# A change to a kernel

A Trainium2 kernel in raw Bass. Each change is traced through the code before it is run; then its result is given, and at the end why.

## The inputs

From the reference program:

~~~python
kernel_name = 'mk_xattn_ffn_d1_seqx_r4_282c24'
~~~

The reference program's inputs, by name, type and shape:

~~~text
x: float32 [32, 256, 256]
ctx_1024: float32 [32, 120, 256]
L0_xattn_Wq: float32 [256, 256]
L0_xattn_Wk: float32 [256, 256]
L0_xattn_Wv: float32 [256, 256]
L0_xattn_Wp: float32 [256, 256]
L0_xattn_bp: float32 [256]
L0_ffn_norm_weight: float32 [256]
L0_ffn_router_weight: float32 [16, 256]
L0_ffn_router_bias: float32 [16]
L0_ffn_fc1_weight: float32 [16, 1024, 256]
L0_ffn_fc1_bias: float32 [16, 1024]
L0_ffn_fc2_weight: float32 [16, 256, 1024]
L0_ffn_fc2_bias: float32 [16, 256]
~~~

## The kernel

This version passes the check below. Parts that the changes do not touch are left out, as marked.

~~~python
import concourse.bass as bass
from concourse import mybir
from contextlib import ExitStack
FP32 = mybir.dt.float32
FP32R = mybir.dt.float32r
BF16 = mybir.dt.bfloat16
FP16 = mybir.dt.float16
I32 = mybir.dt.int32
U32 = mybir.dt.uint32
ALU = mybir.AluOpType
ACT = mybir.ActivationFunctionType
AX = mybir.AxisListType
P = 128
B, S, D = 32, 256, 256
M = 120
H, DH = 16, 16
KD = D // P
TB = S // P
N = B * S
NT = N // P
E = 16
F = 1024
KF = F // P
CAP = N // E
NC = 8
CT = N // NC
TC = NT // NC
GT = CAP // P
GROUPS = ((0, 2), (2, 4), (4, 8), (8, 12), (12, 16))
SA, SB = 32, 16
EPS = 1e-5
SCALE = DH ** -0.5
HP = P // 2
HN, HALVES, HE = 4, 2, 2
MAX_ROW = 3
NQ = TB * HN
NCONST = 7
GMAX = float(CAP) - 0.5
ROUNDS = 8
CLOCK = (24, 8)
ALONE = 2
HT = CT // 2
SMAX = GMAX - NC * HT / 2
# ... lines 44 to 49 stand in the diff
    halves = [XG[u][:, :, :].rearrange("p g d -> p (g d)")[:, HT * v:HT * (v + 1)] for u in range(2) for v in range(2)]
    return logits, columns, halves[0], halves[1], halves[2:4]
def attention_phase(nc, ctx, sem, bank, ident, L, search_tiles, search_consts, x, ctxT, wq, wk, wv, wp, bp, nw, rw, rb, out, xn_table):
    def sb(name, shape, dt):
        return ctx.enter_context(nc.sbuf_tensor(name, shape, dt))
    def pair(name, shape, dt):
        return [sb(f"{name}{u}", shape, dt) for u in range(2)]
    wq_sb, wk_sb, wv_sb, wp_sb = (sb(n, [P, KD, D], FP32) for n in ("wq_sb", "wk_sb", "wv_sb", "wp_sb"))
    bp_sb = sb("bp_sb", [P, D], FP32)
    nw_sb = sb("nw_sb", [P, KD], FP32)
    rw_sb = sb("rw_sb", [P, KD, E], FP32)
    rb_sb = sb("rb_sb", [P, E], FP32)
    minus_half = sb("minus_half", [P, TB], FP32)
    warm = sb("warm", [P, 1], FP32)
    no_max = sb("no_max", [H, S], FP32)
    ones = sb("ones", [HALVES, H * M], FP32)
    X = pair("X", [P, TB, D], FP32)
    XB = pair("XB", [P, TB, D], FP32)
    CTX = pair("CTX", [P, KD, M], FP32)
    bn1, mv1, rstd1 = pair("bn1", [P, TB, 6], FP32), pair("mv1", [P, TB, 2], FP32), pair("rstd1", [P, TB], FP32)
    ve1 = pair("ve1", [P, TB], FP32)
    XN = pair("XN", [P, TB, D], FP32)
    XNT = pair("XNT", [P, KD, S], FP32)
    QH, QL = sb("QH", [P, HE, S], FP32R), sb("QL", [P, HE, S], FP32R)
    KH, KL = sb("KH", [P, HALVES, HE, M], FP32R), sb("KL", [P, HALVES, HE, M], FP32R)
    QX = pair("QX", [P, HN * HE, S], FP32R)
    KX = pair("KX", [P, HN, HALVES, HE, M], FP32R)
    VA = pair("VA", [P, H, DH, 2], FP32)
    NM = pair("NM", [P, TB, H], FP32)
    NMT = sb("NMT", [H, S], FP32R)
    PT = pair("PT", [P, H, S], FP32)
    PVS = sb("PVS", [P, 2, 2 * S], FP32)
    OC, RC, RR = (sb(n, [P, KD, S], FP32) for n in ("OC", "RC", "RR"))
    OT = pair("OT", [P, KD, S], FP32)
    X1 = pair("X1", [P, TB, D], FP32)
    bn2, mv2, rstd2 = pair("bn2", [P, TB, 6], FP32), pair("mv2", [P, TB, 2], FP32), pair("rstd2", [P, TB], FP32)
    ve2 = pair("ve2", [P, TB], FP32)
    XN2 = pair("XN2", [P, TB, D], FP32)
    XN2T = pair("XN2T", [P, KD, S], FP32)
    LT, LPF, odd, _, (not_sign, even) = search_views(search_tiles)
    LP, mx = LPF.rearrange("p (j q) -> p j q", j=TC), search_tiles[3]
    EARLY = TC - TB
    smax_bank = bank[0:2]
    logits_t = bank[0:2]
    def score_bank(b, n):
        return bank[0:2] if known(b) and b == B - 1 and n % 2 else bank[2:4]
    pv_bank = [bank[4], bank[6]]
    value_bank, proj_bank = bank[4], bank[4]
    xn_bank, max_bank, logit_bank = bank[5], bank[5], bank[5]
    key_bank = bank[6]
    query_bank, xn2_bank = bank[7], bank[7]
    wk_loaded, w_loaded = sem("wk_loaded"), sem("w_loaded")
    x_loaded = [sem(f"x_loaded{u}") for u in range(2)]
    ctx_loaded = [sem(f"ctx_loaded{u}") for u in range(2)]
    x1_stored = [sem(f"x1_stored{u}") for u in range(2)]
    xn2_stored = [sem(f"xn2_stored{u}") for u in range(2)]
    qx_moved = [sem(f"qx_moved{u}") for u in range(2)]
    kx_moved = [sem(f"kx_moved{u}") for u in range(2)]
    max_moved = [sem(f"max_moved{u}") for u in range(2)]
    ones_moved = sem("ones_moved")
    oc_moved, rc_moved = sem("oc_moved"), sem("rc_moved")
    pool_const, dve_const, search_const = sem("pool_const"), sem("dve_const"), sem("search_const")
    stats1_a, stats1_ready = sem("stats1_a"), sem("stats1_ready")
    ve1_ready, rstd1_ready = sem("ve1_ready"), sem("rstd1_ready")
    xn_ready, xb_ready = sem("xn_ready"), sem("xb_ready")
    xnT_done, xnT_ready = sem("xnT_done"), sem("xnT_ready")
    q_done, qh_ready, ql_ready = sem("q_done"), sem("qh_ready"), sem("ql_ready")
    k_done, kh_ready, kl_ready = sem("k_done"), sem("kh_ready"), sem("kl_ready")
    v_done, va_ready = sem("v_done"), sem("va_ready")
    smax_done, max_ready = sem("smax_done"), sem("max_ready")
    nmT_done, nmT_ready = sem("nmT_done"), sem("nmT_ready")
    score_done, exp_ready = sem("score_done"), sem("exp_ready")
    pv_done, pvs0_ready, pvs1_ready = sem("pv_done"), sem("pvs0_ready"), sem("pvs1_ready")
    rr_ready, oT_ready = sem("rr_ready"), sem("oT_ready")
    proj_done, x1_ready = sem("proj_done"), sem("x1_ready")
    stats2_a, stats2_ready = sem("stats2_a"), sem("stats2_ready")
    ve2_ready, rstd2_ready = sem("ve2_ready"), sem("rstd2_ready")
    xn2_ready = sem("xn2_ready")
    xn2T_done, xn2T_ready = sem("xn2T_done"), sem("xn2T_ready")
    logit_done, logit_ready = sem("logit_done"), sem("logit_ready")
# ... lines 130 to 545 left out
    def _(pe):
        pe.wait_ge(pool_const, 2)
        pe.wait_ge(wk_loaded, 16)
        def step(i, c):
# ... lines 550 to 692 left out
            def keep_clock(times):
                for _ in range(times):
                    pe.matmul(bank[3][:, 0:HALVES * M], QX[0][:, 0, 0:P], KX[0][:, 0, :, 0, :], start=True, stop=True)
# ... lines 696 to 710 left out
            if last == 3:
                keep_clock(CLOCK[1])
# ... lines 713 to 729 left out
            if last == 1:
                keep_clock(CLOCK[0])
# ... lines 732 to 766 left out
def routed_phase(nc, ctx, sem, bank, ident, L, search_tiles, search_consts, slot_table, first_ranks, xn_table, w1T, b1, w2T, b2, nw, out):
# ... lines 768 to 775 left out
    W1, W2 = sb("W1", [P, KD, F], FP32), sb("W2", [P, KF, D], FP32)
    W1H, W1L = sb("W1H", [P, KD, F], FP32R), sb("W1L", [P, KD, F], FP32R)
    W2H, W2L = sb("W2H", [P, KF, D], FP32R), sb("W2L", [P, KF, D], FP32R)
    B1, NW = sb("B1", [P, E * KF], FP32), sb("NW", [P, KD], FP32)
# ... lines 780 to 791 left out
    before = sb("before", [P, GT, P], FP16)
# ... lines 793 to 802 left out
    HH, HL = pair("HH", [P, KF, CAP], FP32R), pair("HL", [P, KF, CAP], FP32R)
# ... lines 804 to 806 left out
    cand, missed, both = (sb(n, [P, 1], U32) for n in ("cand", "missed", "both"))
# ... lines 808 to 848 left out
    w1_loaded, w2_loaded, c_loaded = sem("w1_loaded"), sem("w2_loaded"), sem("c_loaded")
    w1h_ready, w1l_ready, w2h_ready, w2l_ready = (sem(n) for n in ("w1h_ready", "w1l_ready", "w2h_ready", "w2l_ready"))
    b2_loaded = [sem(f"b2_loaded{u}") for u in range(2)]
    gathered = [sem(f"gathered{u}") for u in range(2)]
    first_ranked = [sem(f"first_ranked{u}") for u in range(2)]
    first_gated = [sem(f"first_gated{u}") for u in range(2)]
    ranked = [sem(f"ranked{u}") for u in range(2)]
    rank_consts, spread_ready, ends_done, ends_ready = (sem(n) for n in ("rank_consts", "spread_ready", "ends_done", "ends_ready"))
# ... lines 857 to 862 left out
    h_done, hf_ready, hh_ready, hl_ready = sem("h_done"), sem("hf_ready"), sem("hh_ready"), sem("hl_ready")
# ... lines 864 to 869 left out
    def _(sp):
# ... lines 871 to 884 left out
        sp.dma_start(NW[:, :], nw).then_inc(c_loaded, 16)
        sp.dma_start(B1[:, :], b1).then_inc(c_loaded, 16)
# ... lines 887 to 895 left out
        rows = table_rows.rearrange("p j s q -> p (j s q)")
        for e in (2, 0, 1, 3):
            sp.dma_start(slot_table.rearrange("(e c j) w -> e c (j w)", e=E, c=NC)[e], rows[e:P:E, :]).then_inc(early_stored, 16)
        for c in range(NC):
            sp.dma_start(slot_table.rearrange("(e c j) w -> c e (j w)", e=E, c=NC)[c, 4:E, :], rows[E * c + 4:E * (c + 1), :]) \
                .then_inc(slot_stored, 16)
        sp.wait_ge(early_stored, 64)
        sp.wait_ge(slot_stored, 16 * NC)
        sp.wait_ge(gathered[1], 16 * GT)
        load_1(2)
        with sp.Fori(1, E // 2 - 1) as i:
            for u in range(2):
                load_1(2 * i + (u + 1))
                load_2(2 * i + u)
                load_b(2 * i + u, u)
        load_1(E - 1)
        load_2(E - 2)
        load_b(E - 2, 0)
        load_2(E - 1)
        load_b(E - 1, 1)
    @block.gpsimd
    def _(pool):
        def lookup(dst, table, rows, done, gs=range(GT)):
            for g in gs:
                pool.indirect_dma_start(out=dst[:, g, :], out_offset=None, in_=table,
                                        in_offset=bass.IndirectOffsetOnAxis(ap=rows[:, g:g + 1], axis=0)).then_inc(done, 16)
        def ranks(i, u):
            e = 2 * i + u
            pool.wait_ge(ri_ready, e - 1)
            pool.sem_inc(pool_passed, 1)
            lookup(RK[u], slot_table, RI[u], ranked[u])
        def gather(i, u):
            e = 2 * i + u
            pool.wait_ge(idx_ready, e + 1)
            pool.wait_ge(xt_done, e - 1)
            pool.sem_inc(pool_passed, 1)
            lookup(XG[u], xn_table, II[u], gathered[u])
        def add_up(i, u, first):
            e = 2 * i + u
            pool.wait_ge(c_ready, e + 1)
            if not first:
                pool.wait_ge(added, 16 * GT * e)
            pool.sem_inc(pool_passed, 1)
            for g in range(GT):
                pool.indirect_dma_start(out=out, in_=C[u][:, g, :], in_offset=None, compute_op=ALU.add,
                                        out_offset=bass.IndirectOffsetOnAxis(ap=IO[u][:, g:g + 1], axis=0)) \
                    .then_inc(added, 16)
        pool.tensor_scalar(minus_half_e[:, :], same_e16[:, :], -0.5, 0.0, ALU.mult, ALU.add).then_inc(weights_ready, 1)
        pool.iota(s_col[:, :], pattern=[[1, GT]], base=0, channel_multiplier=GT,
                  allow_small_or_imprecise_dtypes=True).then_inc(rank_consts, 1)
        pool.iota(first_row[:, :, :], pattern=[[0, 1], [NT, E]], base=0, channel_multiplier=0,
                  allow_small_or_imprecise_dtypes=True).then_inc(rank_consts, 1)
        pool.iota(p_row[:, :], pattern=[[1, P]], base=0, channel_multiplier=0,
                  allow_small_or_imprecise_dtypes=True).then_inc(rank_consts, 1)
        pool.memset(row_of[:, E:E + 2, :], 0).then_inc(rank_consts, 1)
        pool.memset(ones16[:, :], 1.0).then_inc(rank_consts, 1)
        pool.tensor_tensor(expl, L[:, :, :], mx[:, :, :].to_broadcast([P, NT, E]), ALU.subtract).then_inc(lx_ready, 1)
        pool.wait_ge(ex_ready, 1)
        sum_experts(pool, tree, expl, sum_ready)
        pool.wait_ge(w1h_ready, 2)
        pool.tensor_tensor(W1L[:, :, :], W1[:, :, :], W1H[:, :, :].bitcast(FP32), ALU.subtract).then_inc(w1l_ready, 2)
        pool.wait_ge(w2h_ready, 1)
        pool.tensor_tensor(W2L[:, :, :], W2[:, :, :], W2H[:, :, :].bitcast(FP32), ALU.subtract).then_inc(w2l_ready, 1)
        pool.wait_ge(w1h_ready, 4)
        for k in range(KD):
            pool.tensor_tensor(W1_1[:, 1, k, :, :], W1[:, k, :].rearrange("p (f c) -> p f c", c=P),
                               W1_1[:, 0, k, :, :].bitcast(FP32), ALU.subtract).then_inc(w1l_ready, 1)
        pool.wait_ge(first_stored, 16 * FE)
        pool.wait_ge(row_ready, 1)
        def landed(done, count):
            pool.wait_ge(done, 16 * GT * count)
        lookup(FR[0], first_ranks, row_of[:, 0, :], first_ranked[0])
        lookup(FR[1], first_ranks, row_of[:, 1, :], first_ranked[1], range(GT // 2))
        pool.wait_ge(idx_ready, 1)
        lookup(XG[0], xn_table, II[0], gathered[0])
        lookup(FR[1], first_ranks, row_of[:, 1, :], first_ranked[1], range(GT // 2, GT))
        pool.wait_ge(idx_ready, 2)
        lookup(XG[1], xn_table, II[1], gathered[1])
        pool.wait_ge(early_stored, 64)
        pool.wait_ge(probs_ready, 1)
# ... lines 976 to 993 stand in the diff
        gather(2, 0)
        landed(gathered[0], 3)
        ranks(3, 0)
        add_up(0, 1, False)
        landed(added, 2)
        gather(2, 1)
        with pool.Fori(2, E // 2 - 2) as i:
            ranks(i + 1, 1)
            add_up(i - 1, 0, False)
            gather(i + 1, 0)
            ranks(i + 2, 0)
            add_up(i - 1, 1, False)
            gather(i + 1, 1)
        ranks(E // 2 - 1, 1)
        add_up(E // 2 - 3, 0, False)
        gather(E // 2 - 1, 0)
        add_up(E // 2 - 3, 1, False)
        gather(E // 2 - 1, 1)
        add_up(E // 2 - 2, 0, False)
        add_up(E // 2 - 2, 1, False)
        add_up(E // 2 - 1, 0, False)
        for g in range(GT):
            pool.wait_ge(last_c, g + 1)
            if g == 0:
                pool.wait_ge(added, 16 * GT * (E - 1))
            pool.indirect_dma_start(out=out, in_=C[1][:, g, :], in_offset=None, compute_op=ALU.add,
                                    out_offset=bass.IndirectOffsetOnAxis(ap=IO[1][:, g:g + 1], axis=0)).then_inc(added, 16)
        pool.wait_ge(added, 16 * GT * E)
    @block.vector
    def _(dve):
        n = [0]
        def then(ins):
            n[0] += 1
            ins.then_inc(step_dve, 1)
            dve.wait_ge(step_dve, n[0])
        def decide(turn, r, alone=False):
            m = 3 * ROUNDS * turn + (BASE + 3 * r)
            own = slice(0 if alone else HT, CT)
            dve.tensor_scalar(junk[:, own], LT[:, own], cand[:, :].bitcast(FP32), None, ALU.is_ge, ALU.add,
                              accum_out=count16[:, :]).then_inc(count_ready, 1)
            dve.tensor_scalar(bit[(r + 1) % 2][:, :], bit[r % 2][:, :], 1, None, ALU.logical_shift_right) \
                .then_inc(bit_ready, 1)
            dve.wait_ge(bit_ready, ROUNDS * turn + (r + 2))
            dve.tensor_scalar(both[:, :], cand[:, :], bit[(r + 1) % 2][:, :], None, ALU.bitwise_xor).then_inc(step_dve, 1)
            dve.wait_ge(total_done, ROUNDS * turn + (r + 2))
            dve.tensor_scalar(missed[:, :], cnt_bank[:, 0:1], GMAX if alone else SMAX, bit[r % 2][:, :], ALU.is_lt, ALU.mult) \
                .then_inc(step_dve, 1)
            dve.wait_ge(step_dve, m + 2)
            dve.tensor_scalar(cand[:, :], both[:, :], missed[:, :], None, ALU.bitwise_xor).then_inc(step_dve, 1)
            dve.wait_ge(step_dve, m + 3)
        dve.tensor_scalar(junk, LT, 0.0, None, ALU.is_ge, ALU.add, accum_out=count16[:, :]).then_inc(count_ready, 1)
        dve.memset(bit[0][:, :], 1 << 30).then_inc(bit_ready, 1)
        dve.wait_ge(total_done, 1)
        then(dve.tensor_scalar(missed_i[:, :], cnt_bank[:, 0:1], GMAX, None, ALU.is_lt))
        then(dve.tensor_scalar(cand_i[:, :], missed_i[:, :], 31, 31, ALU.logical_shift_left, ALU.arith_shift_right))
        dve.wait_ge(bit_ready, 1)
        then(dve.tensor_scalar(cand[:, :], cand_i[:, :].bitcast(U32), bit[0][:, :], None, ALU.bitwise_xor))
        assert n[0] == BASE
        for r in range(30 % ROUNDS):
            decide(0, r, r < ALONE)
        with dve.Fori(0, 30 // ROUNDS) as turn:
            for r in range(30 % ROUNDS, 30 % ROUNDS + ROUNDS):
                decide(turn, r)
        decide(0, 30, True)
        n[0] = BASE + 3 * 31
        thr = cand[:, :].bitcast(FP32)
        dve.tensor_scalar(gt, LT, thr, None, ALU.is_gt, ALU.add, accum_out=counts[:, 0:1]).then_inc(step_dve, 1)
        dve.tensor_scalar(eq, LT, thr, None, ALU.is_equal, ALU.add, accum_out=counts[:, 1:2]).then_inc(step_dve, 1)
        n[0] += 2
        dve.wait_ge(step_dve, n[0])
        dve.sem_inc(count_ready, 1)
        then(dve.tensor_tensor_scan(gt_count, gt, zero_row[:, :], zero_row[:, 0:1], ALU.add, ALU.add))
        dve.wait_ge(total_done, 33)
        then(dve.tensor_copy(need[:, 0:4], cnt_bank[:, 0:4]))
        dve.tensor_scalar(need[:, 4:5], need[:, 2:3], need[:, 0:1], float(CAP), ALU.subtract, ALU.add).then_inc(need_ready, 1)
        dve.tensor_tensor(need[:, 5:6], need[:, 2:3], need[:, 3:4], ALU.add).then_inc(need_ready, 1)
        dve.wait_ge(need_ready, 2)
        then(dve.tensor_tensor_scan(eq_count, eq, zero_row[:, :], need[:, 5:6], ALU.add, ALU.add))
        dve.scalar_tensor_tensor(prefix, eq_count, need[:, 4:5], gt_count, ALU.min, ALU.add).then_inc(prefix_ready, 1)
        def spread_of(lo, hi):
# ... lines 1074 to 1133 left out
        def find_first(u):
            dve.wait_ge(first_ranked[u], 16 * GT)
            count(u, FR, first_place, range(GT))
            dve.wait_ge(place_ready, u + 1)
            numbers(u, u, first_place)
        def pick_first(u):
            dve.wait_ge(first_gated[u], 16 * GT)
            pick(u, u, first_rows[u], first_place)
        def find(i, u, r):
            if r == 0:
                dve.wait_ge(ranked[u], 16 * GT * i)
                dve.sem_inc(dve_passed, 1)
            count(u, RK, place, (r,))
            if r == GT - 1:
                dve.wait_ge(gathered[u], 16 * GT * i)
                dve.wait_ge(place_ready, 2 * i + u + 1)
                numbers(2 * i + u, u, place)
        def find_gates(i, u):
            e = 2 * i + u
            dve.wait_ge(ranked[u], 16 * GT * i)
            dve.sem_inc(dve_passed, 1)
            pick(e, u, RK[u], place)
            if not isinstance(e, int) or e + 2 < E:
                dve.wait_ge(gate_found, e + 1)
                next_rows(e, u)
        def split_1(e, half):
            fs = slice(F // 2 * half, F // 2 * (half + 1))
            dve.wait_ge(w1h_ready, 2 * e + half + 1)
            dve.wait_ge(h_done, KF * e - KF // 2 * (1 - half))
            dve.tensor_tensor(W1L[:, :, fs], W1[:, :, fs], W1H[:, :, fs].bitcast(FP32), ALU.subtract).then_inc(w1l_ready, 1)
        def split_2(e):
            dve.wait_ge(w2h_ready, e + 1)
            dve.wait_ge(y_done, e)
            dve.tensor_tensor(W2L[:, :, :], W2[:, :, :], W2H[:, :, :].bitcast(FP32), ALU.subtract).then_inc(w2l_ready, 1)
        def columns(i, u):
            e = 2 * i + u
            dve.wait_ge(xt_done, e + 1)
            for k in range(KD):
                ins = dve.tensor_scalar(XTH[u][:, k, :], xt_bank[k][:, :], NW[:, k:k + 1], None, ALU.mult)
            ins.then_inc(xth_ready, 1)
            dve.wait_ge(xth_ready, e + 1)
            for k in range(KD):
                ins = dve.scalar_tensor_tensor(XTL[u][:, k, :], xt_bank[k][:, :], NW[:, k:k + 1],
                                               XTH[u][:, k, :].bitcast(FP32), ALU.mult, ALU.subtract)
            ins.then_inc(xt_ready, 1)
        def low(i, u, f):
            e = 2 * i + u
            dve.wait_ge(hh_ready, KF * e + (f + 1))
            dve.tensor_tensor(HL[u][:, f, :], HF[f % 4], HH[u][:, f, :].bitcast(FP32), ALU.subtract).then_inc(hl_ready, 1)
        def hidden(i, u):
            e = 2 * i + u
            for f in range(KF):
                if f >= KF - GT and (not isinstance(e, int) or e + 2 < E):
                    find(i + 1, u, f - (KF - GT))
                low(i, u, f)
        def contributions(i, u, first=False):
            e = 2 * i + u
            if not first:
                dve.wait_ge(added, 16 * GT * (e - 1))
            if not first or u:
                dve.wait_ge(c_ready, e)
            dve.wait_ge(gate_found, e + 1)
            dve.tensor_copy(GK[u][:, :], all_gates[:, bass.ds(e, 1), :].rearrange("p o g -> p (o g)")).then_inc(gk_ready, 1)
            dve.wait_ge(idx_ready, e + 1)
            dve.tensor_copy(IO[u][:, :], out_row[:, bass.ds(e, 1), :].rearrange("p o g -> p (o g)"))
            dve.wait_ge(y_done, e + 1)
            dve.wait_ge(b2_loaded[u], 16 * (i + 1))
            for j in range(2):
                ins = dve.tensor_tensor(Y0[:, 2 * j:2 * j + 2, :], y_bank[j][:, :].rearrange("p (g d) -> p g d", d=D),
                                        B2[u][:, :].rearrange("p (o d) -> p o d", o=1).to_broadcast([P, 2, D]), ALU.add)
            ins.then_inc(y0_ready, 1)
            dve.wait_ge(y0_ready, e + 2)
            dve.wait_ge(gk_ready, e + 1)
            for g in range(GT):
                ins = dve.tensor_scalar(C[u][:, g, :], Y0[:, g, :], GK[u][:, g:g + 1], None, ALU.mult)
            ins.then_inc(c_ready, 1)
        def turn(i, u):
            e = 2 * i + u
            split_1(e, 0)
            split_1(e, 1)
            columns(i, u)
            find_gates(i + u, 1 - u)
            contributions(i - 1, u, False)
            split_2(e - 1)
            hidden(i, u)
        dve.wait_ge(rank_consts, 5)
        dve.wait_ge(prefix_ready, 1)
        then(dve.tensor_copy(tails[:, 0:TC, 0], prefix[:, P - 1:CT:P]))
        spread_of(0, 2)
        dve.wait_ge(ends_done, 1)
        ends_of(0, 2, first_ends_bank[:, 0:2 * NT])
        dve.wait_ge(ends_ready, 1)
        tiles(0)
        then(dve.tensor_scalar(need[:, 6:7], need[:, 5:6], need[:, 4:5], None, ALU.min))
        dve.tensor_tensor(chosen[:, 0:1], prefix[:, 0:1], need[:, 6:7], ALU.subtract)
        dve.tensor_tensor(chosen[:, 1:CT], prefix[:, 1:CT], prefix[:, 0:CT - 1], ALU.subtract).then_inc(chosen_ready, 1)
        spread_of(2, E)
        dve.wait_ge(sum_ready, 4)
        dve.reciprocal(rsm, tree[3]).then_inc(rsm_ready, 1)
        dve.wait_ge(rsm_ready, 1)
        dve.tensor_tensor(probs[:, :, :], expl, rsm.to_broadcast([P, NT, E]), ALU.mult).then_inc(probs_ready, 1)
        find_first(0)
        gate_values()
# ... lines 1237 to 1250 stand in the diff
            if f == 2:
# ... lines 1252 to 1274 stand in the diff
        columns(1, 1)
        find_gates(2, 0)
        contributions(0, 1, True)
        split_2(2)
        hidden(1, 1)
        tiles(4)
        with dve.Fori(2, E // 2 - 1) as i:
            turn(i, 0)
            turn(i, 1)
        turn(E // 2 - 1, 0)
        split_1(E - 1, 0)
        split_1(E - 1, 1)
        columns(E // 2 - 1, 1)
        contributions(E // 2 - 2, 1)
        split_2(E - 2)
        for f in range(KF):
            if f == 2:
                contributions(E // 2 - 1, 0)
                split_2(E - 1)
            low(E // 2 - 1, 1, f)
        dve.wait_ge(added, 16 * GT * (E - 2))
        dve.wait_ge(c_ready, E - 1)
        dve.wait_ge(idx_ready, E)
        dve.tensor_copy(IO[1][:, :], out_row[:, E - 1, :])
        dve.wait_ge(gate_found, E)
        dve.tensor_copy(GK[1][:, :], all_gates[:, E - 1, :]).then_inc(gk_ready, 1)
        dve.wait_ge(gk_ready, E)
        dve.wait_ge(b2_loaded[1], 16 * (E // 2))
        for g in range(GT):
            dve.wait_ge(last_done, g + 1)
            dve.tensor_tensor(Y0[:, g, :], last_bank[g][:, 0:D], B2[1][:, :], ALU.add).then_inc(last_ready, 1)
            dve.wait_ge(last_ready, g + 1)
            dve.tensor_scalar(C[1][:, g, :], Y0[:, g, :], GK[1][:, g:g + 1], None, ALU.mult).then_inc(last_c, 1)
    @block.scalar
    def _(act):
        def split_1(e, half):
            fs = slice(F // 2 * half, F // 2 * (half + 1))
            act.wait_ge(w1_loaded, 16 * (e + 1))
            act.wait_ge(h_done, KF * e - KF // 2 * (1 - half))
            act.activation(W1H[:, :, fs], W1[:, :, fs], ACT.Copy).then_inc(w1h_ready, 1)
        def split_2(e):
            act.wait_ge(w2_loaded, 16 * (e + 1))
            act.wait_ge(y_done, e)
            act.activation(W2H[:, :, :], W2[:, :, :], ACT.Copy).then_inc(w2h_ready, 1)
        def gelu(i, u, f):
            e = 2 * i + u
            act.wait_ge(h_done, KF * e + (f + 1))
            if not isinstance(e, int) or e > 0 or f >= 4:
                act.wait_ge(hl_ready, KF * e + (f - 3))
            act.activation(HF[f % 4], h_bank[f % 4][:, :], ACT.Gelu, bias=B1[:, bass.ds(KF * e + f, 1)]).then_inc(hf_ready, 1)
        def high(i, u, f):
            e = 2 * i + u
            act.wait_ge(hf_ready, KF * e + (f + 1))
            act.activation(HH[u][:, f, :], HF[f % 4], ACT.Copy).then_inc(hh_ready, 1)
        def hidden(i, u, first=False):
            e = 2 * i + u
            for f in range(KF):
                gelu(i, u, f)
                if f == 0 and not first:
                    act.wait_ge(y_done, e - 1)
                if f:
                    high(i, u, f - 1)
            high(i, u, KF - 1)
        act.wait_ge(lx_ready, 1)
        act.activation(expl, expl, ACT.Exp).then_inc(ex_ready, 1)
        def signs(r):
            act.wait_ge(step_dve, BASE + 3 * r)
            with nc.allow_low_precision(reason="a whole number of at most 512"):
                act.activation(sign_of, odd, ACT.Sign, bias=cand[:, :].bitcast(FP32), scale=-1.0, accum_out=sign16[:, :]) \
                    .then_inc(signs_ready, 1)
        for r in range(ALONE, 30):
            signs(r)
            if FIRST_W1 <= r < FIRST_W1 + 4:
                k, half = (r - FIRST_W1) // 2, (r - FIRST_W1) % 2
                w = slice(F // 2 * half, F // 2 * (half + 1))
                if r == FIRST_W1:
                    act.wait_ge(w1_loaded, 16)
                ins = act.activation(W1H[:, k, w], W1[:, k, w], ACT.Copy)
                if half:
                    ins.then_inc(w1h_ready, 1)
# ... lines 1355 to 1361 left out
            if SECOND_W1 <= r < SECOND_W1 + 4:
                k, half = (r - SECOND_W1) // 2, (r - SECOND_W1) % 2
                fs = slice(KF // 2 * half, KF // 2 * (half + 1))
# ... lines 1365 to 1369 left out
        act.wait_ge(c_loaded, 32)
# ... lines 1371 to 1379 left out
        hidden(0, 0, True)
        hidden(0, 1, True)
        with act.Fori(1, E // 2 - 1) as i:
            for u in range(2):
                split_1(2 * i + u, 0)
                split_1(2 * i + u, 1)
                split_2(2 * i + (u - 1))
                hidden(i, u)
        split_1(E - 2, 0)
        split_1(E - 2, 1)
        split_2(E - 3)
        hidden(E // 2 - 1, 0)
        split_1(E - 1, 0)
        split_1(E - 1, 1)
        split_2(E - 2)
        for f in range(KF):
            if f == 2:
                high(E // 2 - 1, 1, f - 1)
                split_2(E - 1)
# ... lines 1399 to 1403 left out
        high(E // 2 - 1, 1, KF - 1)
    @block.tensor
    def _(pe):
        def total(turn, r, alone=False):
            pe.wait_ge(count_ready, ROUNDS * turn + (r + 1))
            ins = pe.matmul(cnt_bank[:, 0:1], same_e16[:, :], count16[:, :], start=True, stop=alone)
            if not alone:
                pe.wait_ge(signs_ready, ROUNDS * turn + (r - ALONE))
                ins = pe.matmul(cnt_bank[:, 0:1], minus_half_e[:, :], sign16[:, :], start=False, stop=True)
            ins.then_inc(total_done, 1)
        pe.wait_ge(weights_ready, 1)
        for r in range(31 % ROUNDS):
            total(0, r, r <= ALONE)
        with pe.Fori(0, 31 // ROUNDS) as turn:
            for r in range(31 % ROUNDS, 31 % ROUNDS + ROUNDS):
                total(turn, r)
        total(0, 31, True)
        pe.wait_ge(count_ready, 33)
        pe.matmul(cnt_bank[:, 0:2], same_e[:, :], counts[:, :], start=True, stop=True)
        pe.matmul(cnt_bank[:, 2:4], same_e_below[:, :], counts[:, :], start=True, stop=True).then_inc(total_done, 1)
        def columns(i, u, first=False):
            e = 2 * i + u
            pe.wait_ge(gathered[u], 16 * GT * (i + 1))
            if not first:
                pe.wait_ge(xt_ready, e)
            for k in range(KD):
                for g in range(GT):
                    ins = pe.transpose(xt_bank[k][:, g * P:(g + 1) * P], XG[u][:, g, k * P:(k + 1) * P], ident[:, :])
            ins.then_inc(xt_done, 1)
        def three(o, wh, wl, xh, xl, first, last):
            pe.matmul(o, wh, xh, start=first, stop=False)
            pe.matmul(o, wh, xl, start=False, stop=False)
            return pe.matmul(o, wl, xh, start=False, stop=last)
        def product(i, u, f, high, low, first=False):
            e = 2 * i + u
            if not first or f >= 4:
                pe.wait_ge(hf_ready, KF * e + (f - 3))
            for k in range(KD):
                ins = three(h_bank[f % 4][:, :], high[k], low[k], XTH[u][:, k, :], XTL[u][:, k, :], k == 0, k == KD - 1)
            ins.then_inc(h_done, 1)
        def up(i, u, fs, first=False):
            e = 2 * i + u
            for f in fs:
                w = slice(f * P, (f + 1) * P)
                if f == 0:
                    pe.wait_ge(xt_ready, e + 1)
                if f % (KF // 2) == 0:
                    pe.wait_ge(w1l_ready, 2 * e + 2 * f // KF + 1)
                product(i, u, f, [W1H[:, k, w] for k in range(KD)], [W1L[:, k, w] for k in range(KD)], first)
        def up_1():
            pe.wait_ge(xt_ready, 2)
            pe.wait_ge(w1l_ready, 4)
            for f in range(KF):
                product(0, 1, f, [HH[1][:, f, k * P:(k + 1) * P] for k in range(KD)],
                        [HH[1][:, f, (KD + k) * P:(KD + k + 1) * P] for k in range(KD)])
        def down_block(o, u, g, f):
            w = slice(g * P, (g + 1) * P)
            return three(o, HH[u][:, f, w], HL[u][:, f, w], W2H[:, f, :], W2L[:, f, :], f == 0, f == KF - 1)
        def down(i, u, between=None):
            e = 2 * i + u
            pe.wait_ge(y0_ready, e + 1)
            pe.wait_ge(w2l_ready, e + 1)
            pe.wait_ge(hl_ready, KF * (e + 1))
            for g in range(GT):
                if g == GT // 2 and between:
                    columns(*between)
                for f in range(KF):
                    ins = down_block(y_bank[g // 2][:, (g % 2) * D:(g % 2 + 1) * D], u, g, f)
            ins.then_inc(y_done, 1)
        def keep_clock(times):
            for _ in range(times):
                pe.matmul(first_ends_bank[:, :], ones16[:, :], spread[:, 8:16, :, :].rearrange("p e c j -> p (e c j)"), start=True, stop=True)
        pe.wait_ge(rank_consts, 5)
        pe.wait_ge(spread_ready, 1)
        pe.matmul(first_ends_bank[:, 0:2 * NT], ones16[:, :], spread[:, 0:2, :, :].rearrange("p e c j -> p (e c j)"),
                  start=True, stop=True).then_inc(ends_done, 1)
        pe.wait_ge(chosen_ready, 1)
        for j in range(TC):
            ins = pe.transpose(taken_bank[j // 4][:, P * (j % 4):P * (j % 4 + 1)], chosen[:, P * j:P * (j + 1)], ident[:, :])
        ins.then_inc(taken_done, 1)
        pe.wait_ge(spread_ready, 2)
        pe.matmul(ends_bank[0][:, 0:6 * NT], ones16[:, :], spread[:, 2:8, :, :].rearrange("p e c j -> p (e c j)"),
# ... lines 1486 to 1498 stand in the diff
        up_1()
        with pe.Fori(0, E // 2 - 2) as i:
            for u in range(2):
                down(i, u, (i + 1, u))
                up(i + 1, u, range(KF))
        down(E // 2 - 2, 0, (E // 2 - 1, 0))
        up(E // 2 - 1, 0, range(KF))
        down(E // 2 - 2, 1, (E // 2 - 1, 1))
        up(E // 2 - 1, 1, range(2))
        down(E // 2 - 1, 0)
        up(E // 2 - 1, 1, range(2, KF))
        pe.wait_ge(w2l_ready, E)
        for f in range(KF):
            pe.wait_ge(hl_ready, KF * (E - 1) + (f + 1))
            for g in range(GT // 2):
                ins = down_block(last_bank[g][:, 0:D], 1, g, f)
                if f == KF - 1:
                    ins.then_inc(last_done, 1)
        pe.wait_ge(y0_ready, E)
        for g in range(GT // 2, GT):
            for f in range(KF):
                ins = down_block(last_bank[g][:, 0:D], 1, g, f)
            ins.then_inc(last_done, 1)
def program(nc, x, ctxT, wq, wk, wv, wp, bp, nw, rw, rb, w1T, b1, w2T, b2, out):
    xn_table = nc.dram_tensor("xn_table", [N, D], FP32, kind="Internal").ap()
    slot_table = nc.dram_tensor("slot_table", [E * NT, 2 * P], FP32, kind="Internal").ap()
    first_ranks = nc.dram_tensor("first_ranks", [FE * NT, P], FP32, kind="Internal").ap()
    with ExitStack() as ctx:
        def sem(name):
            return ctx.enter_context(nc.semaphore(name))
        bank = [ctx.enter_context(nc.psum_tensor(f"bank{n}", [P, 512], FP32)) for n in range(8)]
        ident = ctx.enter_context(nc.sbuf_tensor("ident", [P, P], FP32))
        L = ctx.enter_context(nc.sbuf_tensor("L", [P, NT, E], FP32))
        search_consts = [ctx.enter_context(nc.sbuf_tensor(name, shape, dt)) for name, shape, dt in
                         (("same_e", [P, P], FP32), ("same_e_below", [P, P], FP32), ("same_e16", [P, P], FP16),
                          ("zero_row", [P, CT], FP32))]
        search_tiles = [ctx.enter_context(nc.sbuf_tensor(name, shape, FP32)) for name, shape in
                        (("hf4", [P, 4, CAP]), ("XG0", [P, GT, D]), ("XG1", [P, GT, D]), ("gate_total", [P, NT, 1]))]
        with ExitStack() as phase:
            attention_phase(nc, phase, sem, bank, ident, L, search_tiles, search_consts, x, ctxT, wq, wk, wv, wp, bp, nw, rw, rb, out, xn_table)
        with ExitStack() as phase:
            routed_phase(nc, phase, sem, bank, ident, L, search_tiles, search_consts, slot_table, first_ranks, xn_table, w1T, b1, w2T, b2,
                         nw, out.rearrange("b s d -> (b s) d"))
def kernel(**inputs):
    import numpy as np
    import concourse.bacc as bacc
    from concourse.bass_utils import run_bass_kernel_spmd
    t = np.ascontiguousarray
    def by_head(w):
        return t(np.reshape(np.transpose(np.reshape(w, (D, HN, HALVES, HE, DH)), (0, 3, 2, 4, 1)), (D, D)))
    laid = {
        "x": t(inputs["x"]),
        "ctxT": t(np.transpose(inputs["ctx_1024"], (0, 2, 1))),
        "wq": by_head(inputs["L0_xattn_Wq"]), "wk": by_head(inputs["L0_xattn_Wk"]),
        "wv": t(inputs["L0_xattn_Wv"]),
        "wp": t(np.reshape(np.transpose(np.reshape(inputs["L0_xattn_Wp"], (2, KD, 4, DH, D)), (1, 2, 3, 0, 4)), (D, D))),
        "bp": t(inputs["L0_xattn_bp"]),
        "nw": t(np.transpose(np.reshape(inputs["L0_ffn_norm_weight"], (KD, P)))),
        "rw": t(np.transpose(inputs["L0_ffn_router_weight"])), "rb": t(inputs["L0_ffn_router_bias"]),
        "w1T": t(np.transpose(inputs["L0_ffn_fc1_weight"], (0, 2, 1))),
        "b1": t(np.transpose(np.reshape(inputs["L0_ffn_fc1_bias"], (E * KF, P)))),
        "w2T": t(np.transpose(inputs["L0_ffn_fc2_weight"], (0, 2, 1))),
        "b2": t(inputs["L0_ffn_fc2_bias"]),
    }
    nc = bacc.Bacc("TRN2", target_bir_lowering=False, num_devices=1)
    args = [nc.dram_tensor(f"{name}_dram", a.shape, mybir.dt.from_np(a.dtype), kind="ExternalInput").ap()
            for name, a in laid.items()]
    out = nc.dram_tensor("out_dram", (B, S, D), FP32, kind="ExternalOutput").ap()
    program(nc, *args, out)
    r = run_bass_kernel_spmd(nc, [{f"{name}_dram": a for name, a in laid.items()}], core_ids=[0])
    return r.results[0]["out_dram"]
~~~

## The check

Each version is built for the chip and then run in the instruction-level simulator with its race detector on. The run must end, and the outputs must be finite and agree with the reference within bounds. A version can fail by a data race, a semaphore race, a deadlock, NaN or inf, wrong values, a read of memory that it has not written, or a refusal by the build. The simulator fills memory that was never written with NaN and refuses most reads of bytes that still belong to an earlier tile.

## Change 1, to the kernel above

~~~diff
--- before.py
+++ after.py
@@ -44,6 +44,7 @@
 BASE = 3
 FIRST_W1, FIRST_W2, SECOND_W1 = 3, 8, 20
 FE = 2
+BEFORE_GATES, BEFORE_FIRST = 30, 11
 def search_views(tiles):
     hf4, XG = tiles[0], tiles[1:3]
     logits, columns = (hf4[:, 2 * v:2 * (v + 1), :].rearrange("p n s -> p (n s)") for v in range(2))
@@ -976,18 +977,19 @@
         landed(gathered[1], 1)
         ranks(1, 0)
         landed(ranked[0], 1)
+        gather(1, 0)
+        landed(gathered[0], 2)
         lookup(first_rows[0], slot_table, row_of[:, 0, :], first_gated[0])
         landed(first_gated[0], 1)
         lookup(first_rows[1], slot_table, row_of[:, 1, :], first_gated[1])
-        gather(1, 0)
-        landed(gathered[0], 2)
+        landed(first_gated[1], 1)
         ranks(1, 1)
         landed(ranked[1], 1)
+        gather(1, 1)
+        landed(gathered[1], 2)
         pool.wait_ge(slot_stored, 16 * NC)
         ranks(2, 0)
         landed(ranked[0], 2)
-        gather(1, 1)
-        landed(gathered[1], 2)
         ranks(2, 1)
         add_up(0, 0, True)
         landed(added, 1)
@@ -1237,14 +1239,14 @@
         dve.wait_ge(ends_done, 2)
         ends_of(2, 8, ends_bank[0][:, 0:6 * NT])
         ends_of(8, 16, ends_bank[1][:, :])
+        dve.wait_ge(c_loaded, 32)
+        columns(0, 0)
+        find_first(1)
         dve.wait_ge(ends_ready, 3)
         tiles(1)
         dve.wait_ge(row_ready, 2)
         next_rows(0, 0)
         next_rows(1, 1)
-        dve.wait_ge(c_loaded, 32)
-        columns(0, 0)
-        find_first(1)
         dve.wait_ge(table_ready, 1)
         dve.sem_inc(y0_ready, 1)
         for f in range(KF):
@@ -1252,23 +1254,30 @@
                 tiles(2)
             if f == 5:
                 columns(0, 1)
+            if f == KF - 1:
+                find(1, 0, 0)
+                find(1, 0, 1)
             low(0, 0, f)
+        find(1, 0, 2)
+        find(1, 0, 3)
         for f in range(KF):
-            if f < GT:
-                find(1, 0, f)
             low(0, 1, f)
         split_1(2, 0)
         split_1(2, 1)
         columns(1, 0)
         pick_first(0)
+        contributions(0, 0, True)
+        split_2(1)
         pick_first(1)
         find_gates(1, 0)
+        for f in range(KF):
+            if f == GT:
+                for r in range(GT):
+                    find(1, 1, r)
+                find_gates(1, 1)
+            low(1, 0, f)
         for r in range(GT):
-            find(1, 1, r)
-        find_gates(1, 1)
-        contributions(0, 0, True)
-        split_2(1)
-        hidden(1, 0)
+            find(2, 0, r)
         tiles(3)
         split_1(3, 0)
         split_1(3, 1)
@@ -1486,13 +1495,13 @@
                   start=True, stop=True)
         pe.matmul(ends_bank[1][:, :], ones16[:, :], spread[:, 8:16, :, :].rearrange("p e c j -> p (e c j)"),
                   start=True, stop=True).then_inc(ends_done, 1)
+        keep_clock(BEFORE_GATES)
         pe.wait_ge(gates_ready, 1)
         for j in range(TC):
             ins = pe.transpose(gates_bank[j // 4][:, P * (j % 4):P * (j % 4 + 1)], gates[:, j, :], ident[:, :])
         ins.then_inc(gates_t_done, 1)
-        keep_clock(6)
         columns(0, 0, True)
-        keep_clock(12)
+        keep_clock(BEFORE_FIRST)
         up(0, 0, range(5), True)
         columns(0, 1)
         up(0, 0, range(5, KF), True)
~~~

### Trace

1. The hunks, in order:
   - Constants: two new repeat counts, 30 and 11.
   - Pool start-up: `gather(1, 0)` moves ahead of the `first_rows` lookups, `landed(first_gated[1], 1)` is added, and `gather(1, 1)` moves ahead of the `slot_stored` wait and `ranks(2, 0)`.
   - DVE: `columns(0, 0)` and `find_first(1)` move ahead of `tiles(1)` and the two `next_rows`.
   - DVE: `find(1, 0, *)` moves to the end of the expert-0 `low` loop. `contributions(0, 0, True)` and `split_2(1)` move between the two `pick_first` calls. `find(1, 1, *)` and `find_gates(1, 1)` move into the middle of `low(1, 0, *)`. `find(2, 0, *)` follows that loop.
   - PE: `keep_clock(6)` after the gate transposes becomes `keep_clock(30)` before the `gates_ready` wait, and 12 becomes 11.

2. PE filler. Could `keep_clock(30)` overwrite `first_ends_bank` before DVE has read it? The reader is `ends_of(0, 2, first_ends_bank[...])`. DVE waits `ends_ready` 1, then writes `chosen` with `chosen_ready`, and PE has already passed `pe.wait_ge(chosen_ready, 1)`. The read is therefore over. The operands are `ones16` (`rank_consts` 5) and `spread[:, 8:16]` (`spread_ready` 2), both waited on. The bank map is left out. In the passing code the filler ran after the gate transposes and after the expert-0 column transposes and overwrote neither, so its bank is neither of those. The count, taken, ends, gates and first-ends areas fill exactly eight banks if they are distinct.

3. `columns(0, 0)` earlier on DVE. Does `xt_done` 1 need anything now behind it? PE needs `gates_ready` (`gate_values()`, still earlier) and `gathered[0]` at 64. Pool issues that lookup after `idx_ready` 1, from `find_first(0)`, also earlier. `row_ready` 1 precedes it. Nothing in that chain needs `tiles(1)`, so there is no cycle.

4. Earlier `xt_ready` 1 also releases `up(0, 0, range(5))`, which writes `h_bank`. If those banks are the ends banks, are the reads done? Both `ends_of` calls stay ahead of `columns(0, 0)`. The Trainium skill says the VectorE queue is strict FIFO, and `columns` holds a wait on `xth_ready` before raising `xt_ready`. `wait_ge(ends_ready, 3)` still stands before `tiles(1)`, its consumer. `NW` is covered by `wait_ge(c_loaded, 32)`, which moved with it.

5. `find_first(1)` earlier needs `first_ranked[1]` at 64. Pool issues the second half of that lookup right after `XG[0]`, with no need for `next_rows`. `idx_ready` reaches 2, then Pool fills `XG[1]`. Later `next_rows(0, 0)` and `(1, 1)` give `ri_ready` 1 and 2 after `row_ready` 2. The order of `place_ready` stays 1, 2, then 3 and 4.

6. `find(1, 0, 0)` before `low(0, 0, 7)`: it waits for `ranked[0]` at 64 while `hl_ready` is 7. Pool reaches `ranks(1, 0)` through `gathered[1]`, `early_stored`, `probs_ready` and `ri_ready` 1; none of the printed waits needs `hl_ready` 8. The SP lines before the stores are left out. At r = 3, `gathered[0]` at 64 guards the rewrite of `II[0]`, and `idx_ready` becomes 3.

7. Pool, first stretch: `gather(1, 0)` needs `idx_ready` 3 (step 6) and `xt_done` 1, so PE is finished with the old `XG[0]`. It lands as `gathered[0]` 128. Then `first_rows[0]` and `first_rows[1]` are fetched and landed, then `ranks(1, 1)` on `ri_ready` 2. None of this waits on a late DVE event.

8. DVE after `low(0, 1, *)`: `split_1(2, *)` wants `h_done` 12 and 16, from `up_1`. `columns(1, 0)` wants `xt_done` 3: PE is inside `down(0, 0, (1, 0))`, with `y0_ready` 1 from the `sem_inc`, `hl_ready` 8, `gathered[0]` 128 and `xt_ready` 2. All are available.

9. `contributions(0, 0, True)` between the picks. Are its inputs there? `gate_found` 1 comes from `pick_first(0)` and `idx_ready` 1 is old. `y_done` 1 follows the second half of `down(0, 0)`, which has no further wait. `y0_ready` goes 1 to 2, matching `wait_ge(y0_ready, e + 2)` with e = 0. `c_ready` becomes 1. `split_2(1)` needs `w2h_ready` 2: ACT does it after `y_done` 1 and its `split_1(2, *)`. The pick for expert 1 no longer precedes it, but only expert 0's row of `all_gates` is read.

10. Could `first_rows[1]` share bytes with `Y0` or `C[0]`, now written before `pick_first(1)`? Its allocation is left out. If it uses `C[u]`, index 0 is consumed by `pick_first(0)` before `C[0]` is written, and index 1 is untouched. No printed line shows a clash; this remains the unseen risk.

11. Middle of `low(1, 0, *)`. Trips f = 0..3 need `hh_ready` 17..20. PE `up(1, 0)` has `xt_ready` 3 and `w1l_ready` 5 and 6. ACT's gelu at f = 4 needs `hl_ready` 17, given by trip 0, so `high` of f = 3 follows. Overwriting `HL[0]` is safe since `y_done` 1 was waited on in step 9.
   At f = 4 `find(1, 1, 0)` waits for `ranked[1]` at 64 (step 7). At r = 3 it waits for `gathered[1]` at 64 and `place_ready` 4, and raises `idx_ready` to 4. `find_gates(1, 1)` raises `gate_found` to 4 (0, 1, 2, 3 were picked in order) and `ri_ready` to 4. Trips 4..7 follow; gelu at f = 7 needs `hl_ready` 20, present.

12. Pool, second stretch: `gather(1, 1)` needs `idx_ready` 4 and `xt_done` 2, both reached; the earlier `landed(gathered[1], 1)` keeps its increments apart from the first 64. SP's wait for 64 on that semaphore is met by those first lookups alone. Then come `slot_stored` and `ranks(2, 0)` on `ri_ready` 3. `RK[0]` is free because `gate_found` 3 was waited on before `next_rows`.
   `find(2, 0, 0)` on DVE wants `ranked[0]` 128, which needs `gather(1, 1)` landed; its `idx_ready` 4 came earlier on DVE. No cycle. Is `slot_stored` needed by `gather(1, 1)`? It reads `xn_table`, not `slot_table`.

13. Onward: `find(2, 0, 3)` sees `gathered[0]` 128 and raises `idx_ready` to 5. PE `down(0, 1, (1, 1))` has `y0_ready` 2, `w2l_ready` 2 and `gathered[1]` 128, so `columns(1, 1)` gets `xt_done` 4. Pool does `ranks(2, 1)` on `ri_ready` 4, `add_up(0, 0)` on `c_ready` 1, and `gather(2, 0)` on `idx_ready` 5. The state entering the loops equals the old one. `pool_passed` has the same total; only its fourth and fifth increments swap, and no printed line waits on it.

14. Weighing: every moved wait is met by an event earlier in its chain, and buffer reuse stays guarded. The riskiest new access is the `Y0`/`C[0]` write before `pick_first(1)`, with its data ordered by `gate_found` 1 and `y_done` 1. A hidden alias there would give a race. The forecast is a pass.

Verdict before the run: it passes the check (chance of passing: 83 in 100).

### Result

The version passed the check.

## Why change 1 passed

A near version failed with a data race:

~~~text
PsumBankConflict: PSUM bank conflict (core 0): DVE READ(bank4) and the earlier PE WRITE(bank4) both use PSUM bank 4, partitions 0-31, and nothing orders them: the earlier instruction is PE instruction #2620 and engine DVE is only synchronized with PE instructions through #2591.
Prior Instruction I-6067 :  PE Matmult out=[dt.float32@bank4_set:[[512, 128], [1, 512]]] in=[dt.float32r@XTH0_set+512:[[1024, 128], [1, 512]], dt.float32r@W1L_set+1280:[[2048, 128], [1, 128]]] start_tensor_calc=False stop_tensor_calc=True tile_size=(128, 128) tile_position=(0, 0)  update:S[h_done]++1
[cut]
~~~

From that version to this one:

~~~diff
--- before.py
+++ after.py
@@ -1237,10 +1237,10 @@
         find_first(0)
         gate_values()
+        dve.wait_ge(ends_done, 2)
+        ends_of(2, 8, ends_bank[0][:, 0:6 * NT])
+        ends_of(8, 16, ends_bank[1][:, :])
         dve.wait_ge(c_loaded, 32)
         columns(0, 0)
         find_first(1)
-        dve.wait_ge(ends_done, 2)
-        ends_of(2, 8, ends_bank[0][:, 0:6 * NT])
-        ends_of(8, 16, ends_bank[1][:, :])
         dve.wait_ge(ends_ready, 3)
         tiles(1)
~~~

The easiest place to break was the earlier `columns(0, 0)`. Its `xt_ready` increment lets PE start `up(0, 0, range(5), True)`, and for f below 4 `product` has no `hf_ready` wait when `first` is true. PE therefore writes `h_bank` as soon as `xt_ready` and `w1l_ready` allow.

What keeps it right is that `ends_of(2, 8, ...)` and `ends_of(8, 16, ...)` stand before `columns(0, 0)` on the DVE queue. The ends reads thus precede the increment that releases PE.

In the near version they came after `columns(0, 0)` and `find_first(1)`. The message's PE write fits `product(0, 0, 2, ...)`: `W1L_set+1280` is k = 1, f = 2 (1024 + 256), `XTH0_set+512` is k = 1, and it updates `h_done`. So `h_bank[2]` is bank 4.

The DVE read is not named; likely it is an `ends_of` read of `ends_bank`. DVE was synchronized only through #2591, likely the last transpose, which raises `xt_done`: 11 fillers plus 18 matmuls of f = 0 to 2 give #2620. The later `wait_ge(ends_done, 2)` adds nothing past that.

The rule is the message's: two engines on one bank and partitions need an ordering. The Trainium skill also forbids unsynchronized access to the same bank and quadrant.

On a chip. No chip run of this version is shown, and a pass in the simulator leaves that open.

The trace in hindsight. The forecast was right. Step 4 decided it: it asked whether `xt_ready` 1 releases writes into banks that `ends_of` still reads, and closed that with the order of the DVE queue. Its "If those banks are the ends banks" was conditional because the bank map is left out; the near message makes the overlap likely by naming bank 4 as a product target.

Step 14 ranked the possible alias of step 10 as riskiest; the pass settles that doubt for the simulator, as it does step 6's left-out SP lines. Steps 2, 4 and 10 rested partly on left-out allocations.

To carry over. When a consumer that raises a semaphore is moved earlier, find which PSUM writes that semaphore releases on TensorE, and check that every earlier read of those banks still precedes the increment.
